# A change to a kernel

A Trainium2 kernel in raw Bass. Each change is traced through the code before it is run; then its result is given, and at the end why.

## The inputs

The reference program's inputs, by name, type and shape:

~~~text
L0_attn_x: float32 [4, 512, 128]
L0_attn_W_in: float32 [128, 128]
L0_attn_b_in: float32 [128]
L0_attn_log_A: float32 [128]
L0_attn_B_vec: float32 [128]
L0_attn_C: float32 [128, 128]
L0_attn_D: float32 [128]
L0_ffn_w_gate: float32 [352, 128]
L0_ffn_w_up: float32 [352, 128]
L0_ffn_w_down: float32 [128, 352]
L1_attn_Wq: float32 [128, 1024]
L1_attn_Wk: float32 [128, 1024]
L1_attn_Wv: float32 [128, 1024]
L1_attn_pre_proj: float32 [16, 16]
L1_attn_post_proj: float32 [16, 16]
L1_attn_mem_k: float32 [16, 16, 64]
L1_attn_mem_v: float32 [16, 16, 64]
L1_attn_Wo: float32 [1024, 128]
L1_attn_bo: float32 [128]
L1_ffn_w12: float32 [8, 256, 128]
L1_ffn_w3: float32 [8, 128, 128]
L1_ffn_shared_w1: float32 [512, 128]
L1_ffn_shared_w2: float32 [512, 128]
L1_ffn_shared_w3: float32 [128, 512]
L1_ffn_router_w: float32 [8, 128]
L1_ffn_expert_bias: float32 [8]
~~~

## The kernel

This version passes the check below. Parts that the changes do not touch are left out, as marked.

~~~python
import concourse.bass as bass
from concourse import mybir
from contextlib import ExitStack
F32 = mybir.dt.float32
I32 = mybir.dt.int32
BF16 = mybir.dt.bfloat16
ALU = mybir.AluOpType
ACT = mybir.ActivationFunctionType
AX = mybir.AxisListType
P = 128
B, T, D = 4, 512, 128
TT = T // P
FI, QB = 352, 16
FCH = [(0, 128), (128, 128), (256, 96)]
H, DH, MEM, TOPK = 16, 64, 16, 64
C = H * DH // P
HD = D + MEM
PART = P // H
PAIRS = P // PART * HD
NE, RH, SH = 8, 128, 4
UNITS = NE + SH
W = MEM + T
NT = [MEM + P * (t + 1) for t in range(TT)]
OFF = [sum(NT[:t]) for t in range(TT)]
STOT = sum(NT)
HEADS = B * H
TURNS = [(t, jt) for jt in range(TT) for t in range(jt, TT)]
DOWN = 2.0 ** -64
HIDDEN = -2.0 ** -4
LOW = -3e38
REST = 0x7FFFFFFF
TWO = 0x40000000
LEAST = 2.0 ** -126
WIN = 8
AIM = TOPK - 0.5
GAIN = 0.7
BELOW = -16.0
SAMPLE = (48, 128)
EPS = 1e-5
def mix_jobs():
    for i in range(2):
        for lo in range(0, PAIRS, 512):
            yield i, lo, min(PAIRS, lo + 512)
    yield 2, 0, 2 * D
ORDER = [(b, u) for pair in ((0, 1), (2, 3)) for us in (range(SH), range(SH, UNITS)) for b in pair for u in us]
def unit(i):
    return ORDER[i]
def last_unit(b):
    return ORDER.index((b, UNITS - 1))
def mixed_layers_kernel(nc, xT, W_in, b_in, log_A, B_vec, Cm, Dv, w_gate, w_up, w_down, WqT, WkT, WvT,
                        pre, post, memkT, memvT, Wo, bo, w12T, w3T, s1T, s2T, s3T, rwT, ebias, steer, outT):
    ctx = ExitStack()
    with ctx:
        def sb(name, shape, dt=F32):
            return ctx.enter_context(nc.sbuf_tensor(name, shape, dt))
        def pb(name, cols):
            return ctx.enter_context(nc.psum_tensor(name, [P, cols], F32))
        names = {}
        def sem(name):
            if name not in names:
                names[name] = ctx.enter_context(nc.semaphore(name))
            return names[name]
# ... lines 63 to 89 left out
        AT, G = per_head[0][:, :, 0:D], per_head[0][:, :, D:HD]
        Bw, UmT = per_head[1][:, :, 0:D], per_head[1][:, :, D:HD]
        um_turned = sb("um_turned", [P, H, MEM])
        heads_store = [nc.dram_tensor(f"heads_store{i}", [P, H * HD], F32, kind="Internal").ap() for i in range(2)]
        mixed_store = [nc.dram_tensor(f"mixed_store{i}", [P, PAIRS], F32, kind="Internal").ap() for i in range(2)]
# ... lines 95 to 114 left out
        Y = [sb(f"Y{i}", [P, W]) for i in range(2)]
        U_st = [turned[:, 3 + i, :].rearrange("p (t d) -> p t d", t=TT) for i in range(2)]
        PT = turned[:, 0:3, :].rearrange("p i n -> p (i n)")[:, 0:P * len(TURNS)]
# ... lines 118 to 125 left out
        def tiles_of(flat):
            return [flat[:, OFF[t]:OFF[t] + NT[t]] for t in range(TT)]
        y = [tiles_of(mixed_flat[:, STOT * i:STOT * i + STOT]) for i in range(2)]
        near = tiles_of(mixed_flat[:, 2 * STOT:3 * STOT])
        steer_s = sb("steer_s", [P, 6, TT])
        size = [sb(f"size{i}", [P, TT]) for i in range(2)]
        cf = [sb(f"cf{i}", [P, 5, TT]) for i in range(2)]
# ... lines 133 to 137 left out
        least = sb("least", [P, 1])
        over = [sb(f"over{i}", [P, TT]) for i in range(2)]
        unread = [sb(f"unread{i}", [P, STOT], BF16) for i in range(3)]
        away = sb("away", [P, TT])
        away2 = sb("away2", [P, TT])
        flips = sb("flips", [P, TT], I32)
# ... lines 144 to 146 left out
        pick = sb("pick", [P, TT, 2 * WIN])
# ... lines 148 to 157 left out
        RT = B * TT
# ... lines 159 to 184 left out
        loads = {
            "w_small": [(win_s[:, :], W_in), (c_s[:, :], Cm), (vecs[:, 0:1], b_in), (vecs[:, 1:2], log_A),
                        (vecs[:, 2:3], B_vec), (vecs[:, 3:4], Dv), (vecs[:, 4:5], bo), (steer_s[:, :, :], steer)],
            "w_fp4": [(wg_raw[:, i, 0:2, :], w[0:256, :].rearrange("(c p) d -> p c d", p=P))
                      for i, w in enumerate((w_gate, w_up))]
# ... lines 190 to 197 left out
        LOADED = {k: 16 * len(v) for k, v in loads.items()}
# ... lines 199 to 230 left out
        def _(pe):
# ... lines 232 to 264 left out
            def means(q, sequences):
                for b in sequences:
                    if q == 0:
                        pe.wait_ge(sem(f"x_loaded{b}"), 16)
                    else:
                        pe.wait_ge(sem("res_ready"), b + 1)
                    mm(quad[b], mean_w[:, :], xr[:, b, :], start=True, stop=True).then_inc(sem("ln_mean"), 1)
            def deviations(q):
                for b in range(B):
                    pe.wait_ge(sem("ln_sq"), B * q + b + 1)
                    for t in range(TT):
                        last = mm(quad[b][:, t:t + 1], sq[:, b, t * P:t * P + P], mean_w[:, 0:1], start=True, stop=True)
                    last.then_inc(sem("ln_var"), 1)
                for b in range(B):
                    pe.wait_ge(sem("ln_diag"), B * q + b + 1)
                    mm(quad[b], ones_w[:, :], diag[:, b, :], start=True, stop=True).then_inc(sem("ln_wide"), 1)
# ... lines 281 to 312 left out
            def gate_up(b, tiles):
                pe.wait_ge(sem("xqT_copied"), b + 1)
                for t in tiles:
                    i = TT * b + t
                    if i >= 2:
                        pe.wait_ge(sem("h_tok_done"), i - 1)
                    mm(quad[i % 2][:, 0:FI], sq[:, b, t * P:t * P + P], guT[:, 0, :], start=True, stop=True)
                    mm(quad[2 + i % 2][:, 0:FI], sq[:, b, t * P:t * P + P], guT[:, 1, :], start=True, stop=True).then_inc(sem("gu_done"), 1)
# ... lines 321 to 332 left out
            def mean3(b):
                pe.wait_ge(sem("res_ready"), B + b + 1)
                mm(ln3_bank[b], mean_w[:, :], xr[:, b, :], start=True, stop=True).then_inc(sem("ln_mean"), 1)
            def var3(b):
                pe.wait_ge(sem("ln_sq"), 2 * B + b + 1)
                for t in range(TT):
                    last = mm(ln3_bank[b][:, t:t + 1], sq[:, b, t * P:t * P + P], mean_w[:, 0:1], start=True, stop=True)
                last.then_inc(sem("ln_var"), 1)
            def wide3(b):
                pe.wait_ge(sem("ln_diag"), 2 * B + b + 1)
                mm(ln3_bank[b], ones_w[:, :], diag3[b], start=True, stop=True).then_inc(sem("ln_wide"), 1)
# ... lines 344 to 356 left out
            def keys(g):
                b, h = divmod(g, H)
                if g >= 4:
                    pe.wait_ge(sem("u_copied"), g - 3)
                elif g:
                    pe.wait_ge(sem("y_copied"), g)
                mm(bE[:, :], AT[:, h, :], xn[:, b, :], start=True, stop=True).then_inc(sem("y_done"), 1)
            def projected(g):
                b, h = divmod(g, H)
                pe.wait_ge(sem("y_copied"), min(g + 4, HEADS))
                for jt in range(TT):
                    done = mm(bE[:, jt * P:jt * P + P], xn[:, b, jt * P:jt * P + P], Bw[:, h, :], start=True, stop=True)
                done.then_inc(sem("projected"), 1)
# ... lines 370 to 387 left out
            def turn_weights(g):
                pe.wait_ge(sem("spread_ready"), g + 1)
                for k, (t, jt) in enumerate(TURNS):
                    a = MEM + jt * P
                    last = mm(bFGI[:, k * P:k * P + P], Ex[g % 2][:, t, a:a + P], spread[:, t, :], start=True, stop=True)
                last.then_inc(sem("turned_all"), 1)
# ... lines 394 to 406 left out
            def found(g):
                pe.wait_ge(sem("pick_ready"), g + 1)
                mm(hits_in, ones_w[:, 0:1], pick[:, :, :], start=True, stop=True).then_inc(sem("hits_ready"), 1)
            def turn_memory(b):
                pe.wait_ge(sem("mem_ready"), H * (b + 1))
                pe.wait_ge(sem("pt_copied"), H * (b + 1))
                for i in range(2):
                    for t in range(TT):
                        last = nc.tensor.transpose(bFGI[:, i * T + t * P:i * T + t * P + P], mem_w[:, t, 8 * i:8 * i + 8, :], ident[:, :])
                last.then_inc(sem("memT_done"), 1)
            def memory_values(b):
                pe.wait_ge(sem("memT_copied"), b + 1)
                for i in range(2):
                    last = mm(bH[:, :], Um[:, i, :], memT[:, i, :], start=False, stop=i == 1)
                last.then_inc(sem("att_done"), 1)
# ... lines 422 to 450 left out
            def mean4(b):
                pe.wait_ge(sem("sum_taken"), b + 1)
                mm(ln4_bank[b], mean_w[:, :], xr[:, b, :], start=True, stop=True).then_inc(sem("ln_mean"), 1)
            def var4(b):
                pe.wait_ge(sem("ln_sq"), 3 * B + b + 1)
                for t in range(TT):
                    last = mm(ln4_bank[b][:, t:t + 1], sq[:, b, t * P:t * P + P], mean_w[:, 0:1], start=True, stop=True)
                last.then_inc(sem("ln_var"), 1)
            def wide4(b):
                pe.wait_ge(sem("ln_diag"), 3 * B + b + 1)
                mm(ln4_bank[b], ones_w[:, :], diag4[b], start=True, stop=True).then_inc(sem("ln_wide"), 1)
            def route(b):
                pe.wait_ge(sem("ln_out"), 3 * B + b + 1)
                for t in range(TT):
                    last = mm(bE[:, (TT * b + t) * NE:(TT * b + t + 1) * NE], xn[:, b, t * P:t * P + P], rw_s[:, :], start=True, stop=True)
                last.then_inc(sem("route_done"), 1)
            def turn_gates(b):
                pe.wait_ge(sem("gates_ready"), b + 1)
                if b % 2:
                    pe.wait_ge(sem("gT_copied"), b)
                for t in range(TT):
                    last = mm(octo[4][0:3 * NE, t * P:t * P + P], gates[:, TT * b + t, :], ident_h[:, :], start=True, stop=True)
                last.then_inc(sem("gT_done"), 1)
# ... lines 474 to 488 left out
            def down4(i):
                b, u = unit(i)
                if u == 0 and b >= 2:
                    pe.wait_ge(sem("out_ready"), b - 1)
                pe.wait_ge(sem("mo_ready"), i + 1)
                w = s3_s[:, u, :] if u < SH else w3_s[:, u - SH, :]
                last = mm(octo[6 + b % 2], w, mo_h[:, i % 2, :], start=u == 0, stop=u == UNITS - 1)
                last.then_inc(sem("mo_down"), 1)
# ... lines 497 to 556 left out
        def _(act):
            cp = ACT.Copy
            jobs = enumerate(mix_jobs())
            def head_copies(i):
                for k in range(2):
                    for half in range(2):
                        act.wait_ge(sem(f"heads_done{half}"), 3 * i + k + 1)
                        nc.scalar.activation(per_head[i][:, 8 * k + half:8 * k + 8:2, 0:D], octo[4 + 2 * half + k].rearrange("p (h d) -> p h d", h=4), cp).then_inc(sem("heads_copied"), 1)
                for half in range(2):
                    act.wait_ge(sem(f"heads_done{half}"), 3 * i + 3)
                    nc.scalar.activation(per_head[i][:, half:H:2, D:HD], octo[4 + 2 * half][:, 0:C * MEM].rearrange("p (h m) -> p h m", h=C), cp).then_inc(sem("heads_copied"), 1)
            def mix_copy(k=1):
                for _ in range(k):
                    j, (i, lo, hi) = next(jobs)
                    act.wait_ge(sem("mix_done"), j + 1)
                    if i == 0:
                        last = nc.scalar.activation(turned_heads[0][:, lo:hi], bH[:, 0:hi - lo], cp, scale=float(DH) ** -0.5)
                    elif i == 1:
                        last = nc.scalar.activation(turned_heads[1][:, lo:hi], bH[:, 0:hi - lo], cp)
                    else:
                        last = nc.scalar.activation(Um[:, :, :], bI[:, 0:2 * P].rearrange("p (i d) -> p i d", i=2), cp)
                    last.then_inc(sem("mix_copied"), 1)
            def squares(q, sequences):
                for b in sequences:
                    act.wait_ge(sem("ln_xc"), B * q + b + 1)
                    nc.scalar.activation(sq[:, b, :], xc[:, b, :], ACT.Square).then_inc(sem("ln_sq"), 1)
            def diagonals(q, sequences=range(B)):
                for b in sequences:
                    to = diag3[b] if q == 2 else diag[:, b, :]
                    act.wait_ge(sem("ln_inv"), B * q + b + 1)
                    nc.scalar.activation(rstd[:, TT * b:TT * b + TT], rstd[:, TT * b:TT * b + TT], ACT.Sqrt)
                    act.drain()
                    for t in range(TT):
                        last = nc.scalar.activation(to[:, t * P:t * P + P], ident[:, :], cp, scale=rstd[:, TT * b + t:TT * b + t + 1])
                    last.then_inc(sem("ln_diag"), 1)
            act.wait_ge(sem("ident_ready"), 1)
            squares(0, range(B))
            diagonals(0)
            act.wait_ge(sem("w_small"), LOADED["w_small"])
            nc.scalar.activation(negA[:, :], vecs[:, 1:2], ACT.Exp).then_inc(sem("expA"), 1)
            act.wait_ge(sem("bB_ready"), 1)
            for b in range(B):
                act.wait_ge(sem("u_done"), b + 1)
                nc.scalar.activation(sq[:, b, :], quad[b], ACT.Identity, scale=vecs[:, 2:3], bias=bB[:, :]).then_inc(sem("scan_in_ready"), 1)
            head_copies(0)
            head_copies(1)
            squares(1, range(B))
            diagonals(1)
            for b in range(B):
                act.wait_ge(sem("xt_done"), b + 1)
                nc.scalar.activation(xc[:, b, :], quad[b], cp).then_inc(sem("x_tok_ready"), 1)
            act.wait_ge(sem("w4_turned"), 1)
            for i in range(2):
                nc.scalar.activation(guT[:, i, :], quad[i][:, 0:FI], cp)
            for k, (o, n) in enumerate(FCH):
                last = nc.scalar.activation(wdT[0:n, k, :], quad[2][0:n, k * P:k * P + D], cp)
            last.then_inc(sem("w4_copied"), 1)
            mix_copy(2)
            def silus(b, tiles):
                for i in (TT * b + t for t in tiles):
                    act.wait_ge(sem("gu_done"), i + 1)
                    nc.scalar.activation(hsilu[:, i % 2, :], quad[i % 2][:, 0:FI], ACT.Silu).then_inc(sem("hsilu_ready"), 1)
            for b in range(B):
                if b == 3:
                    silus(0, range(TT))
                act.wait_ge(sem("xqT_done"), b + 1)
                nc.scalar.activation(sq[:, b, :], octo[4 + b % 3], cp).then_inc(sem("xqT_copied"), 1)
                if b < 2:
                    mix_copy(2 - b)
            def hidden_copies(b):
                banks = (bE, bF, bG) if b < B - 1 else (bF, bG, bI)
                for k, (o, n) in enumerate(FCH):
                    act.wait_ge(sem("hqT_done"), 3 * b + k + 1)
                    nc.scalar.activation(hqT[0:n, b % 2, k, :], banks[k][0:n, :], cp).then_inc(sem("hqT_copied"), 1)
            def key_copy(g):
                act.wait_ge(sem("y_done"), g + 1)
                if g >= 2:
                    act.wait_ge(sem("s_done"), 3 * (g - 1))
                nc.scalar.activation(Y[g % 2][:, MEM:W], bE[:, :], cp).then_inc(sem("y_copied"), 1)
            def first_tally(g):
                act.wait_ge(sem("fetched"), TT * (g + 1))
                act.wait_ge(sem("thr0_ready"), g + 1)
                for t in range(2, TT):
                    last = nc.scalar.activation(unread[1][:, OFF[t]:OFF[t] + NT[t]], Sx[g % 2][:, t, 0:NT[t]], ACT.Sign, bias=cf[g % 2][:, 0, t:t + 1],
                                                accum_out=above[:, t:t + 1])
                last.then_inc(sem("tallied0_last"), 1)
            def tally(g):
                act.wait_ge(sem("nthr1_ready"), g + 1)
                for t in range(TT):
                    last = nc.scalar.activation(unread[0][:, OFF[t]:OFF[t] + NT[t]], Sx[g % 2][:, t, 0:NT[t]], ACT.Sign, bias=nthr[g % 2][0][:, t:t + 1],
                                                accum_out=signs[:, t:t + 1])
                last.then_inc(sem("tallied"), 1)
            def count(g):
                for t in (3, 2, 1, 0):
                    act.wait_ge(sem("y_ready"), TT * g + 4 - t)
                    last = nc.scalar.activation(unread[2][:, OFF[t]:OFF[t] + NT[t]], y[g % 2][t], ACT.Sign, bias=least[:, :],
                                                accum_out=over[g % 2][:, t:t + 1])
                last.then_inc(sem("counted"), 1)
            def weigh(g):
                if g >= 2:
                    act.wait_ge(sem("turned_all"), g - 1)
                    act.wait_ge(sem("mem_ready"), g - 1)
                act.wait_ge(sem("nmax_ready"), g + 1)
                for t in range(TT):
                    nc.scalar.activation(Ex[g % 2][:, t, 0:NT[t]], Sx[g % 2][:, t, 0:NT[t]], ACT.Exp,
                                         bias=nmax[g % 2][:, t:t + 1], scale=1 / DOWN).then_inc(sem("exp_done"), 1)
            def turned_copy(g):
                act.wait_ge(sem("turned_all"), g + 1)
                if g:
                    act.wait_ge(sem("pv_done"), g)
                nc.scalar.activation(PT, bFGI[:, 0:P * len(TURNS)], cp).then_inc(sem("pt_copied"), 1)
            def value_copy(g):
                act.wait_ge(sem("projected"), g + 1)
                if g >= 2:
                    act.wait_ge(sem("pv_done"), g - 1)
                nc.scalar.activation(U_st[g % 2], bE[:, :].rearrange("p (t d) -> p t d", t=TT), cp).then_inc(sem("u_copied"), 1)
            def memory_copies(b):
                act.wait_ge(sem("memT_done"), b + 1)
                nc.scalar.activation(memT, bFGI[:, 0:2 * T].rearrange("p (i n) -> p i n", i=2), cp).then_inc(sem("memT_copied"), 1)
            mix_copy(1)
            silus(1, (0, 1))
            for b in range(B):
                if b < B - 1:
                    silus(b + 1, (2, 3))
                if b == 2:
                    squares(2, (0,))
                if b < 2:
                    mix_copy(2)
                if b == 2:
                    diagonals(2, (0,))
                if b < B - 2:
                    silus(b + 2, (0, 1))
                if b == B - 1:
                    mix_copy(1)
                    key_copy(0)
                hidden_copies(b)
            def roots(first, end):
                act.wait_ge(sem("ln_inv"), 3 * B + end)
                rows = rstd[:, TT * first:TT * end]
                nc.scalar.activation(rows, rows, ACT.Sqrt).then_inc(sem("ln_root"), 1)
            for g in range(-2, HEADS + 1):
                if g == -1:
                    tally(0)
                if g + 3 < HEADS:
                    key_copy(g + 3)
                if 0 < g + 1 < HEADS:
                    tally(g + 1)
                if g == -1:
                    squares(2, (B - 1,))
                    act.wait_ge(sem("ln_inv"), 3 * B)
                    nc.scalar.activation(rstd[:, TT:], rstd[:, TT:], ACT.Sqrt).then_inc(sem("ln_root"), 1)
                if 0 <= g - 1:
                    turned_copy(g - 1)
                if g == HEADS:
                    squares(3, (2,))
                if 0 <= g + 1 < HEADS:
                    weigh(g + 1)
                if 0 <= g < HEADS:
                    value_copy(g)
                if g > 0 and g % H == 0:
                    memory_copies(g // H - 1)
                if 0 <= g + 1 < HEADS:
                    count(g + 1)
                if 0 <= g + 2 < HEADS:
# ... lines 721 to 746 left out
        def _(dve):
            V = nc.vector
            def quant_parts(view, n):
                g = n // QB
                rows = view.shape[0]
                return view.rearrange("p (g k) -> p g k", k=QB), qmax[0:rows, 0:g], qrec[0:rows, 0:g], qe[0:rows, 0:n], (rows, g, QB)
            def quant_scale(view, n):
                blocks, mx, rc, e, whole = quant_parts(view, n)
                V.tensor_reduce(mx, blocks, AX.X, ALU.max, apply_absolute_value=True)
                dve.drain()
                V.tensor_scalar(mx, mx, 1.0 / 6.0, 1e-12, ALU.mult, ALU.max)
                dve.drain()
                V.reciprocal(rc, mx)
                dve.drain()
                V.tensor_scalar(rc, rc, 1.0 - 2.0 ** -23, None, ALU.mult)
                dve.drain()
                V.tensor_tensor(blocks, blocks, rc.unsqueeze(2).broadcast_to(whole), ALU.mult)
                dve.drain()
            def quant_step(view, n):
                blocks, mx, rc, e, whole = quant_parts(view, n)
                V.tensor_scalar(e.bitcast(I32), view.bitcast(I32), 0x7F800000, None, ALU.bitwise_and)
                dve.drain()
                V.tensor_scalar(e, e, 1.0, 1.5 * 2.0 ** 22, ALU.max, ALU.mult)
                dve.drain()
            def quant_round(view, n):
                blocks, mx, rc, e, whole = quant_parts(view, n)
                V.tensor_tensor(view, view, e, ALU.add)
                dve.drain()
                V.tensor_tensor(view, view, e, ALU.subtract)
                dve.drain()
                return V.tensor_tensor(blocks, blocks, mx.unsqueeze(2).broadcast_to(whole), ALU.mult)
            def quantise(view, n):
                quant_scale(view, n)
                quant_step(view, n)
                return quant_round(view, n)
# ... lines 782 to 786 left out
            def centre(q, sequences):
                for b in sequences:
                    dve.wait_ge(sem("ln_mean"), B * q + b + 1)
                    V.tensor_tensor(xc[:, b, :], xr[:, b, :], quad[b], ALU.subtract).then_inc(sem("ln_xc"), 1)
            def deviation(q, b, bank):
                r = rstd[:, TT * b:TT * b + TT]
                dve.wait_ge(sem("ln_var"), B * q + b + 1)
                V.tensor_scalar(r, bank[:, 0:TT], EPS, None, ALU.add)
                dve.drain()
                V.reciprocal(r, r).then_inc(sem("ln_inv"), 1)
            def normed(q, b, bank):
                dve.wait_ge(sem("ln_wide"), B * q + b + 1)
                V.tensor_tensor(xn[:, b, :], xc[:, b, :], bank, ALU.mult).then_inc(sem("ln_out"), 1)
            def scale(q):
                for b in range(B):
                    deviation(q, b, quad[b])
                for b in range(B):
                    normed(q, b, quad[b])
# ... lines 805 to 808 left out
            dve.wait_ge(sem("expA"), 1)
            V.tensor_scalar(negA[:, :], negA[:, :], -1.0, None, ALU.mult)
            dve.drain()
            V.tensor_copy(decay[:, :], negA[:, :].broadcast_to((P, T)))
            dve.drain()
            for b in range(B):
                dve.wait_ge(sem("scan_in_ready"), b + 1)
                V.tensor_tensor_scan(xc[:, b, :], decay[:, :], sq[:, b, :], 0.0, ALU.mult, ALU.add).then_inc(sem("scan_done"), 1)
                V.scalar_tensor_tensor(xr[:, b, :], xn[:, b, :], vecs[:, 3:4], xr[:, b, :], ALU.mult, ALU.add)
            dve.drain()
            for b in range(B):
                dve.wait_ge(sem("y_ssm"), b + 1)
                V.tensor_tensor(xr[:, b, :], xr[:, b, :], octo[4 + b % 3], ALU.add).then_inc(sem("res_ready"), 1)
            def quantise_rows(i):
                quantise(wg_raw[:, i, 0:2, :].rearrange("p c d -> p (c d)"), 2 * D)
                dve.drain()
            def quantise_rest(i):
                quantise(wg_raw[0:96, i, 2, :], D)
                dve.drain()
            centre(1, range(B))
            dve.wait_ge(sem("w_fp4"), LOADED["w_fp4"])
            quantise_rows(0)
            for b in range(B):
                deviation(1, b, quad[b])
            quantise_rest(0)
            quantise_rest(1)
            for b in range(B):
                normed(1, b, quad[b])
            quantise_rows(1)
            quantise(wd_raw[:, :], FI).then_inc(sem("wq4_ready"), 1)
            dve.drain()
            def centre4(b):
                dve.wait_ge(sem("ln_mean"), 3 * B + b + 1)
                V.tensor_tensor(xc[:, b, :], xr[:, b, :], ln4_bank[b], ALU.subtract).then_inc(sem("ln_xc"), 1)
            def hidden(b, tiles):
                for t in tiles:
                    i = TT * b + t
                    dve.wait_ge(sem("hsilu_ready"), i + 1)
                    V.tensor_tensor(h_tok[b][:, t, :], hsilu[:, i % 2, :], quad[2 + i % 2][:, 0:FI], ALU.mult).then_inc(sem("h_tok_done"), 1)
            for b in range(B):
                dve.wait_ge(sem("x_tok_ready"), b + 1)
                quant_scale(xc[:, b, :], T)
                if b == 3:
                    hidden(0, (0, 1))
                quant_step(xc[:, b, :], T)
                if b == 3:
                    hidden(0, (2, 3))
                quant_round(xc[:, b, :], T).then_inc(sem("xq_ready"), 1)
                dve.drain()
            def down_add(b):
                dve.wait_ge(sem("down_done"), b + 1)
                V.tensor_tensor(xr[:, b, :], xr[:, b, :], (bE if b < B - 1 else bH)[:, :], ALU.add).then_inc(sem("res_ready"), 1)
            def centre3(b):
                dve.wait_ge(sem("ln_mean"), 2 * B + b + 1)
                V.tensor_tensor(xc[:, b, :], xr[:, b, :], ln3_bank[b], ALU.subtract).then_inc(sem("ln_xc"), 1)
            for b in range(B):
                h_all, n_all = h_tok[b].rearrange("p t f -> p (t f)"), TT * FI
                dve.drain()
                quant_scale(h_all, n_all)
                if b < B - 1:
                    hidden(b + 1, (0, 1))
                if b == 2:
                    centre3(0)
                if b == B - 1:
                    normed(2, 0, ln3_bank[0])
                quant_step(h_all, n_all)
                if b < B - 1:
                    hidden(b + 1, (2, 3))
                if b:
                    down_add(b - 1)
                if b == 2:
                    deviation(2, 0, ln3_bank[0])
                quant_round(h_all, n_all).then_inc(sem("hq_ready"), 1)
            dve.wait_ge(sem("w_moe"), LOADED["w_moe"])
            dve.wait_ge(sem("masks_ready"), 1)
            def free_for_fetch(g):
                if g >= 2:
                    dve.wait_ge(sem("exp_done"), TT * (g - 1))
                    dve.wait_ge(sem("counted"), g - 1)
            def fetch(g, tiles):
                for t in tiles:
                    if t != 1:
                        dve.wait_ge(sem("s_done"), 3 * g + (1, 0, 2, 3)[t])
                    V.tensor_tensor_reduce(out=Sx[g % 2][:, t, 0:NT[t]], in0=scores_in[t], in1=causal[:, W - NT[t]:W], scale=DOWN, scalar=LOW,
                                           op0=ALU.add, op1=ALU.max, accum_out=rmax[g % 2][:, t:t + 1]).then_inc(sem("fetched"), 1)
            def measure_first(g):
                dve.wait_ge(sem("fetched"), TT * g + 1)
                V.tensor_reduce(size[g % 2][:, 0:1], Sx[g % 2][:, 0, MEM:MEM + SAMPLE[0]], AX.X, ALU.add, apply_absolute_value=True)
            def measure_others(g):
                dve.wait_ge(sem("fetched"), TT * g + 4)
                V.tensor_reduce(size[g % 2][:, 1:TT], Sx[g % 2][:, 1:TT, MEM:MEM + SAMPLE[1]], AX.X, ALU.add,
                                apply_absolute_value=True).then_inc(sem("sized"), 1)
            def tally(g):
                dve.wait_ge(sem("thr0_ready"), g + 1)
                for t in range(2):
                    last = V.tensor_scalar(unread[1][:, OFF[t]:OFF[t] + NT[t]], Sx[g % 2][:, t, 0:NT[t]], cf[g % 2][:, 0, t:t + 1], 0.0, ALU.is_ge, ALU.add,
                                           accum_out=above[:, t:t + 1])
                last.then_inc(sem("tallied0"), 1)
            def flip(g):
                dve.wait_ge(sem("counted"), g + 1)
                V.tensor_tensor(away[:, :], over[g % 2][:, :], steer_s[:, 5, :], ALU.add).then_inc(sem("away_ready"), 1)
                dve.wait_ge(sem("away_ready"), g + 1)
                V.tensor_scalar(flips[:, :], away[:, :].bitcast(I32), REST, TWO, ALU.bitwise_or, ALU.bitwise_xor).then_inc(sem("flips_ready"), 1)
                dve.wait_ge(sem("flips_ready"), g + 1)
                for t in (3, 2, 1, 0):
                    dve.wait_ge(sem("y_ready"), TT * g + 4 - t)
                    V.tensor_scalar(near[t].bitcast(I32), y[g % 2][t].bitcast(I32), flips[:, t:t + 1], None, ALU.bitwise_xor).then_inc(sem("flipped"), 1)
            def nearest(g, tiles):
                for t in tiles:
                    dve.wait_ge(sem("flipped"), TT * g + 4 - t)
                    last = V.max(top[:, t, :], near[t])
                last.then_inc(sem("topped"), 1)
            def read_hits(g):
                dve.wait_ge(sem("hits_ready"), g + 1)
                with nc.allow_low_precision(reason="whole numbers up to 512"):
                    V.tensor_reduce(hits[:, TT:TT + 1], hits_in[:, :, 0:WIN], AX.XY, ALU.add).then_inc(sem("hits_added"), 1)
                    V.tensor_reduce(hits[:, 0:TT], hits_in, AX.X, ALU.add).then_inc(sem("hits_read"), 1)
            def redo_missed(g):
                dve.wait_ge(sem("hits_added"), g + 1)
                dve.wait_ge(sem("hits_read"), g + 1)
                with dve.If(dve.value_load(hits[0:1, TT:TT + 1]) < TT * P):
                    for t in range(TT):
                        V.match_replace(near[t], top[:, t, :], near[t], LOW)
                    with nc.allow_low_precision(reason="whole numbers up to 512"):
                        V.tensor_reduce(hits[:, TT + 1:TT + 2], hits[:, 0:TT], AX.X, ALU.add)
                    dve.drain()
                    for t in range(TT):
                        V.max(further[:, t, :], near[t])
                    dve.drain()
                    V.tensor_tensor(further[:, :, :], pick[:, :, WIN:2 * WIN], further[:, :, :], ALU.mult)
                    dve.drain()
                    V.tensor_reduce(vk_far[:, :], further[:, :, :], AX.X, ALU.add)
                    dve.drain()
                    V.tensor_tensor(vk[:, :], vk[:, :], vk_far[:, :], ALU.add)
                    dve.drain()
                    V.tensor_tensor(yk[:, :].bitcast(I32), vk[:, :].bitcast(I32), flips[:, :], ALU.bitwise_xor)
                    dve.drain()
                    with dve.If(dve.value_load(hits[0:1, TT + 1:TT + 2]) < TT * P):
                        for t in range(TT):
                            V.tensor_copy(near[t], y[g % 2][t])
                        dve.drain()
                        per_tile = [dve.value_load(hits[0:1, t:t + 1]) for t in range(TT)]
                        with dve.Fori(0, TOPK // WIN):
                            for t in range(TT):
                                with dve.If(per_tile[t] < P):
                                    V.max(top_all[:, :], near[t])
                                    dve.drain()
                                    V.tensor_copy(yk[:, t:t + 1], top_all[:, WIN - 1:WIN])
                                    V.match_replace(near[t], top_all[:, :], near[t], LOW)
                                    dve.drain()
            def keep(g):
                for t in range(TT):
                    dve.wait_ge(sem("exp_done"), TT * g + t + 1)
                    V.scalar_tensor_tensor(Ex[g % 2][:, t, 0:NT[t]], y[g % 2][t], yk[:, t:t + 1], Ex[g % 2][:, t, 0:NT[t]],
                                           ALU.is_ge, ALU.mult, accum_out=rsum[:, t:t + 1]).then_inc(sem("kept"), 1)
                dve.wait_ge(sem("kept"), TT * (g + 1))
                V.reciprocal(rinv[g % 2][:, :], rsum[:, :]).then_inc(sem("p_ready"), 1)
            def take_sum(b):
                dve.wait_ge(sem("att_done"), b + 1)
                V.scalar_tensor_tensor(xr[:, b, :], bH[:, :], vecs[:, 4:5], xr[:, b, :], ALU.add, ALU.add).then_inc(sem("sum_taken"), 1)
            def pick_tops(g):
                dve.wait_ge(sem("topped"), 2 * g + 2)
                V.tensor_tensor(picked_top[:, :, :], pick[:, :, 0:WIN], top[:, :, :], ALU.mult).then_inc(sem("top_picked"), 1)
            def add_tops(g):
                dve.wait_ge(sem("top_picked"), g + 1)
                V.tensor_reduce(vk[:, :], picked_top[:, :, :], AX.X, ALU.add).then_inc(sem("vk_ready"), 1)
            def last_kept(g):
                dve.wait_ge(sem("vk_ready"), g + 1)
                V.tensor_tensor(yk[:, :].bitcast(I32), vk[:, :].bitcast(I32), flips[:, :], ALU.bitwise_xor).then_inc(sem("yk_ready"), 1)
            for g in range(-2, HEADS):
                there, coming = 0 <= g, g + 2 < HEADS
                if there:
                    flip(g)
                    nearest(g, (3, 2))
                    nearest(g, (1, 0))
                    if g == 0:
                        for b in range(1, B):
                            normed(2, b, ln3_bank[b])
                    if g > H and g % H == 1:
                        take_sum(g // H - 1)
                    read_hits(g)
                if coming:
                    free_for_fetch(g + 2)
                    fetch(g + 2, (0,))
                if there:
                    pick_tops(g)
                if coming:
                    fetch(g + 2, (1,))
                if there:
                    add_tops(g)
                if coming:
                    fetch(g + 2, (2,))
                if there:
                    last_kept(g)
                if coming:
                    measure_first(g + 2)
                    fetch(g + 2, (3,))
                if there:
                    dve.wait_ge(sem("yk_ready"), g + 1)
                    redo_missed(g)
                if coming:
                    measure_others(g + 2)
                if g == -1:
                    centre3(B - 1)
                    for b in range(1, B):
                        deviation(2, b, ln3_bank[b])
                if there:
                    dve.wait_ge(sem("yk_ready"), g + 1)
                    keep(g)
                if coming:
                    tally(g + 2)
                if g == -2:
                    down_add(B - 1)
                    centre3(1)
                    centre3(2)
                if g == HEADS - 2:
                    centre4(0)
                    centre4(1)
                if g == HEADS - 1:
                    deviation(3, 0, ln4_bank[0])
                    deviation(3, 1, ln4_bank[1])
            def route(b):
                rows = slice(TT * b, TT * b + TT)
                V.tensor_tensor(sbias[:, rows, :], score[:, rows, :], eb_s[:, :].unsqueeze(1).broadcast_to((P, TT, NE)), ALU.add)
                dve.drain()
                other = sbias[:, rows, :].unsqueeze(2).broadcast_to((P, TT, NE, NE))
                mine = sbias[:, rows, :].unsqueeze(3).broadcast_to((P, TT, NE, NE))
                V.tensor_tensor(cmpg, other, mine, ALU.is_gt)
                V.tensor_tensor(cmpe, other, mine, ALU.is_equal)
                dve.drain()
                V.tensor_tensor(cmpe, cmpe, earlier[:, :, :].unsqueeze(1).broadcast_to((P, TT, NE, NE)), ALU.mult)
                dve.drain()
                V.tensor_tensor(cmpg, cmpg, cmpe, ALU.add)
                dve.drain()
                V.tensor_reduce(rank[:, :, :], cmpg, AX.X, ALU.add)
            def weigh_experts(b):
                rows = slice(TT * b, TT * b + TT)
                V.scalar_tensor_tensor(gate[:, :, :], rank[:, :, :], 2.0, score[:, rows, :], ALU.is_lt, ALU.mult)
                dve.drain()
                high, middle, low = (gates[:, rows, NE * i:NE * i + NE] for i in range(3))
                V.tensor_copy(high, gate[:, :, :])
                dve.drain()
                V.tensor_tensor(gate[:, :, :], gate[:, :, :], high, ALU.subtract)
                dve.drain()
                V.tensor_copy(middle, gate[:, :, :])
                dve.drain()
                V.tensor_tensor(low, gate[:, :, :], middle, ALU.subtract).then_inc(sem("gates_ready"), 1)
            def add_out(b):
                dve.wait_ge(sem("mo_down"), last_unit(b) + 1)
                V.tensor_tensor(xc[:, b, :], xr[:, b, :], octo[6 + b % 2], ALU.add).then_inc(sem("out_ready"), 1)
            def weigh_half(i):
                b, u = unit(i)
                dve.wait_ge(sem("mo_silu"), i + 1)
                if i >= 2:
                    dve.wait_ge(sem("mo_down"), i - 1)
                last = V.tensor_tensor(mo_h[:, i % 2, :], mo_s[:, i % 2, :], half_bank[i % 2][1], ALU.mult)
                if u >= SH:
                    dve.drain()
                    last = V.tensor_tensor(mo_h[:, i % 2, :], mo_h[:, i % 2, :], octo[4 + i % 2], ALU.mult)
                last.then_inc(sem("mo_ready"), 1)
            normed(3, 0, ln4_bank[0])
            normed(3, 1, ln4_bank[1])
            centre4(2)
            deviation(3, 2, ln4_bank[2])
            take_sum(B - 1)
            normed(3, 2, ln4_bank[2])
            for i in range(B * UNITS):
                weigh_half(i)
                if i == 0:
                    centre4(3)
                if i == 1:
                    deviation(3, 3, ln4_bank[3])
                if i == 3:
                    normed(3, 3, ln4_bank[3])
                if i == 5:
                    dve.wait_ge(sem("score_ready"), 1)
                for b in range(B):
# ... lines 1086 to 1094 left out
        def _(pool):
# ... lines 1096 to 1119 left out
            def stage_memory_keys(g):
                if g >= 2:
                    pool.wait_ge(sem("s_done"), 3 * (g - 1))
                Gp.tensor_copy(Y[g % 2][:, 0:MEM], G[:, g % H, :]).then_inc(sem("g_staged"), 1)
            def first_threshold(g):
                ph = g % 2
                pool.wait_ge(sem("sized"), g + 1)
                if g >= 2:
                    pool.wait_ge(sem("counted"), g - 1)
                Gp.tensor_tensor(cf[ph][:, :, :], size[ph][:, :].unsqueeze(1).broadcast_to((P, 5, TT)), steer_s[:, 0:5, :],
                                 ALU.mult).then_inc(sem("thr0_ready"), 1)
                Gp.tensor_scalar(nmax[ph][:, :], rmax[ph][:, :], -1 / DOWN, None, ALU.mult).then_inc(sem("nmax_ready"), 1)
            def second_threshold(g):
                ph = g % 2
                pool.wait_ge(sem("tallied0"), g + 1)
                pool.wait_ge(sem("tallied0_last"), g + 1)
                Gp.tensor_tensor(moved[:, :], above[:, :], cf[ph][:, 2, :], ALU.mult)
                pool.drain()
                Gp.tensor_tensor(nthr[ph][0][:, :], moved[:, :], cf[ph][:, 1, :], ALU.add).then_inc(sem("nthr1_ready"), 1)
                pool.drain()
                Gp.tensor_tensor(cf[ph][:, 4, :], nthr[ph][0][:, :], cf[ph][:, 4, :], ALU.add)
            def third_threshold(g):
                ph = g % 2
                pool.wait_ge(sem("tallied"), g + 1)
                Gp.tensor_tensor(moved[:, :], signs[:, :], cf[ph][:, 3, :], ALU.mult)
                pool.drain()
                Gp.tensor_tensor(nthr[ph][1][:, :], moved[:, :], cf[ph][:, 4, :], ALU.add)
                pool.drain().then_inc(sem("nthr2_ready"), 1)
            def shift(g):
                ph = g % 2
                if g >= 2:
                    pool.wait_ge(sem("kept"), TT * (g - 1))
                for t in (3, 2, 1, 0):
                    Gp.tensor_tensor(y[ph][t], Sx[ph][:, t, 0:NT[t]], nthr[ph][1][:, t:t + 1].broadcast_to((P, NT[t])), ALU.add).then_inc(sem("y_ready"), 1)
            def pick_last(g):
                pool.wait_ge(sem("away_ready"), g + 1)
                Gp.tensor_tensor(away2[:, :], away[:, :], away[:, :], ALU.mult)
                pool.drain()
                Gp.tensor_tensor(pick[:, :, :], odd2[:, :].unsqueeze(1).broadcast_to((P, TT, 2 * WIN)),
                                 away2[:, :].unsqueeze(2).broadcast_to((P, TT, 2 * WIN)), ALU.subtract)
                pool.drain()
                Gp.tensor_scalar(pick[:, :, :], pick[:, :, :], 0.0, None, ALU.is_equal).then_inc(sem("pick_ready"), 1)
            def spread_scale(g):
                b, h = divmod(g, H)
                r = rinv[g % 2]
                pool.wait_ge(sem("p_ready"), g + 1)
                if g:
                    pool.wait_ge(sem("turned_all"), g)
                Gp.tensor_tensor(spread[:, :, :], ident[:, :].unsqueeze(1).broadcast_to((P, TT, P)),
                                 r[:, :].unsqueeze(2).broadcast_to((P, TT, P)), ALU.mult).then_inc(sem("spread_ready"), 1)
                if h == 0 and b:
                    pool.wait_ge(sem("memT_done"), b)
                Gp.tensor_tensor(mem_w[:, :, h, :], Ex[g % 2][:, :, 0:MEM], r[:, :].unsqueeze(2).broadcast_to((P, TT, MEM)), ALU.mult).then_inc(sem("mem_ready"), 1)
            for g in range(-3, HEADS):
                if 0 <= g + 1 < HEADS:
                    second_threshold(g + 1)
                if g >= 0:
                    pick_last(g)
                if g + 3 < HEADS:
                    stage_memory_keys(g + 3)
                if 0 <= g + 1 < HEADS:
                    third_threshold(g + 1)
                    shift(g + 1)
                if 0 <= g + 2 < HEADS:
                    first_threshold(g + 2)
                if g == -1:
                    pool.wait_ge(sem("ln_root"), 1)
                    for b in range(1, B):
                        Gp.tensor_tensor(diag3[b].rearrange("p (t n) -> p t n", t=TT), ident[:, :].unsqueeze(1).broadcast_to((P, TT, P)),
                                         rstd[:, TT * b:TT * b + TT].unsqueeze(2).broadcast_to((P, TT, P)), ALU.mult).then_inc(sem("ln_diag"), 1)
                if g >= 0:
                    spread_scale(g)
            for b in range(B):
                pool.wait_ge(sem("ln_root"), max(b, 1) + 1)
                Gp.tensor_tensor(diag4[b].rearrange("p (t n) -> p t n", t=TT), ident[:, :].unsqueeze(1).broadcast_to((P, TT, P)),
                                 rstd[:, TT * b:TT * b + TT].unsqueeze(2).broadcast_to((P, TT, P)), ALU.mult).then_inc(sem("ln_diag"), 1)
def steering():
    from math import erfc, exp, pi, sqrt
    import numpy as np
    out = np.zeros((P, 6, TT), np.float32)
    for t in range(TT):
        for p in range(P):
            n = MEM + P * t + p + 1
            sigma = sqrt(pi / 2) / SAMPLE[min(t, 1)]
            out[p, 5, t] = NT[t] - 2 * min(n, TOPK) + 1
            if n <= TOPK:
                hidden = -HIDDEN * (SAMPLE[0] - 1 - p)
                out[p, 1, t] = -HIDDEN / 2 / hidden if hidden else -BELOW * sigma
                out[p, 0, t] = -out[p, 1, t]
                continue
            lo, hi = -8.0, 8.0
            for _ in range(60):
                z = (lo + hi) / 2
                lo, hi = (z, hi) if n * erfc(z / sqrt(2)) / 2 > AIM else (lo, z)
            slope = n * exp(-z * z / 2) / sqrt(2 * pi)
            step = sigma / slope
            half = GAIN * step / 2
            if t < 2:
                out[p, 0:3, t] = z * sigma, AIM * step - z * sigma, -step
            else:
                out[p, 0:3, t] = -z * sigma, (AIM - NT[t] / 2) * step - z * sigma, -step / 2
            out[p, 3:5, t] = -half, half * (2 * AIM - NT[t])
    return out
def kernel(**inputs):
    import numpy as np
    import concourse.bacc as bacc
    from concourse.bass_utils import run_bass_kernel_spmd
    a = {k: np.asarray(v) for k, v in inputs.items()}
    def col(x):
        return x.reshape(-1, 1)
    def chunked(w):
        return w.reshape(-1, P, w.shape[1]).transpose(1, 0, 2)
    def mem(m):
        return m.transpose(0, 2, 1).reshape(C, P, MEM).transpose(1, 0, 2)
    arrays = {
        "xT": a["L0_attn_x"].transpose(0, 2, 1), "W_in": a["L0_attn_W_in"], "b_in": col(a["L0_attn_b_in"]),
        "log_A": col(a["L0_attn_log_A"]), "B_vec": col(a["L0_attn_B_vec"]), "C": a["L0_attn_C"], "D": col(a["L0_attn_D"]),
        "w_gate": a["L0_ffn_w_gate"], "w_up": a["L0_ffn_w_up"], "w_down": a["L0_ffn_w_down"],
        "WqT": chunked(a["L1_attn_Wq"].T), "WkT": chunked(a["L1_attn_Wk"].T), "WvT": chunked(a["L1_attn_Wv"].T),
        "pre": a["L1_attn_pre_proj"], "post": a["L1_attn_post_proj"].T,
        "memkT": mem(a["L1_attn_mem_k"]), "memvT": mem(a["L1_attn_mem_v"]), "Wo": chunked(a["L1_attn_Wo"]), "bo": col(a["L1_attn_bo"]),
        "w12T": a["L1_ffn_w12"].transpose(2, 0, 1), "w3T": a["L1_ffn_w3"].transpose(2, 0, 1),
        "s1T": a["L1_ffn_shared_w1"].T, "s2T": a["L1_ffn_shared_w2"].T, "s3T": chunked(a["L1_ffn_shared_w3"].T),
        "rwT": a["L1_ffn_router_w"].T, "ebias": a["L1_ffn_expert_bias"].reshape(1, NE),
        "steer": steering(),
    }
    nc = bacc.Bacc("TRN2", target_bir_lowering=False, num_devices=1)
    feeds, args = {}, []
    for name, v in arrays.items():
        v = np.ascontiguousarray(v)
        feeds[f"in_{name}"] = v
        args.append(nc.dram_tensor(f"in_{name}", v.shape, mybir.dt.from_np(v.dtype), kind="ExternalInput").ap())
    args.append(nc.dram_tensor("outT", (B, D, T), F32, kind="ExternalOutput").ap())
    mixed_layers_kernel(nc, *args)
    r = run_bass_kernel_spmd(nc, [feeds], core_ids=[0])
    return np.ascontiguousarray(r.results[0]["outT"].transpose(0, 2, 1))
~~~

## The check

Each version is built for the chip and then run in the instruction-level simulator with its race detector on. The run must end, and the outputs must be finite and agree with the reference within bounds. A version can fail by a data race, a semaphore race, a deadlock, NaN or inf, wrong values, a read of memory that it has not written, or a refusal by the build. The simulator fills memory that was never written with NaN and refuses most reads of bytes that still belong to an earlier tile.

## Change 1, to the kernel above

~~~diff
--- before.py
+++ after.py
@@ -636,7 +636,7 @@
             def first_tally(g):
                 act.wait_ge(sem("fetched"), TT * (g + 1))
                 act.wait_ge(sem("thr0_ready"), g + 1)
-                for t in range(2, TT):
+                for t in range(3, TT):
                     last = nc.scalar.activation(unread[1][:, OFF[t]:OFF[t] + NT[t]], Sx[g % 2][:, t, 0:NT[t]], ACT.Sign, bias=cf[g % 2][:, 0, t:t + 1],
                                                 accum_out=above[:, t:t + 1])
                 last.then_inc(sem("tallied0_last"), 1)
@@ -900,13 +900,15 @@
                                 apply_absolute_value=True).then_inc(sem("sized"), 1)
             def tally(g):
                 dve.wait_ge(sem("thr0_ready"), g + 1)
-                for t in range(2):
+                for t in range(3):
                     last = V.tensor_scalar(unread[1][:, OFF[t]:OFF[t] + NT[t]], Sx[g % 2][:, t, 0:NT[t]], cf[g % 2][:, 0, t:t + 1], 0.0, ALU.is_ge, ALU.add,
                                            accum_out=above[:, t:t + 1])
                 last.then_inc(sem("tallied0"), 1)
             def flip(g):
                 dve.wait_ge(sem("counted"), g + 1)
-                V.tensor_tensor(away[:, :], over[g % 2][:, :], steer_s[:, 5, :], ALU.add).then_inc(sem("away_ready"), 1)
+                for t in (3, 2, 1, 0):
+                    last = V.tensor_scalar(away[:, t:t + 1], over[g % 2][:, t:t + 1], steer_s[:, 5, t:t + 1], None, ALU.add)
+                last.then_inc(sem("away_ready"), 1)
                 dve.wait_ge(sem("away_ready"), g + 1)
                 V.tensor_scalar(flips[:, :], away[:, :].bitcast(I32), REST, TWO, ALU.bitwise_or, ALU.bitwise_xor).then_inc(sem("flips_ready"), 1)
                 dve.wait_ge(sem("flips_ready"), g + 1)
@@ -967,6 +969,7 @@
                 dve.wait_ge(sem("att_done"), b + 1)
                 V.scalar_tensor_tensor(xr[:, b, :], bH[:, :], vecs[:, 4:5], xr[:, b, :], ALU.add, ALU.add).then_inc(sem("sum_taken"), 1)
             def pick_tops(g):
+                dve.wait_ge(sem("pick_ready"), g + 1)
                 dve.wait_ge(sem("topped"), 2 * g + 2)
                 V.tensor_tensor(picked_top[:, :, :], pick[:, :, 0:WIN], top[:, :, :], ALU.mult).then_inc(sem("top_picked"), 1)
             def add_tops(g):
@@ -986,21 +989,16 @@
                             normed(2, b, ln3_bank[b])
                     if g > H and g % H == 1:
                         take_sum(g // H - 1)
+                    pick_tops(g)
                     read_hits(g)
+                    add_tops(g)
                 if coming:
                     free_for_fetch(g + 2)
                     fetch(g + 2, (0,))
                 if there:
-                    pick_tops(g)
-                if coming:
-                    fetch(g + 2, (1,))
-                if there:
-                    add_tops(g)
-                if coming:
-                    fetch(g + 2, (2,))
-                if there:
                     last_kept(g)
                 if coming:
+                    fetch(g + 2, (1, 2))
                     measure_first(g + 2)
                     fetch(g + 2, (3,))
                 if there:
@@ -1214,7 +1212,7 @@
             slope = n * exp(-z * z / 2) / sqrt(2 * pi)
             step = sigma / slope
             half = GAIN * step / 2
-            if t < 2:
+            if t < 3:
                 out[p, 0:3, t] = z * sigma, AIM * step - z * sigma, -step
             else:
                 out[p, 0:3, t] = -z * sigma, (AIM - NT[t] / 2) * step - z * sigma, -step / 2
~~~

### Trace

1. Hunks in order.
 - `first_tally` (ACT): loop shrinks to t = 3. It touches `unread[1]`, `above`, and `tallied0_last`.
 - DVE `tally`: loop grows to t = 0, 1, 2. It touches the same buffers, and `tallied0`.
 - `flip`: one `tensor_tensor` on `away` [P, 4] becomes four `tensor_scalar` on [P, 1] columns, t = 3..0. The last increments `away_ready`.
 - `pick_tops`: gains a wait on `pick_ready` >= g+1.
 - DVE main loop: `pick_tops` goes before `read_hits`, `add_tops` goes right after it, and `last_kept` follows fetch 0. Fetches 1 and 2 come after `last_kept`.
 - `steering`: rows 0:3 of tile t = 2 take the first formula.

2. Coverage of `above`. DVE writes columns 0, 1, 2 and ACT writes column 3, so all four are written. `last` in `first_tally` is bound by the single trip t = 3. The pool reads `above` after `tallied0` >= g+1 and `tallied0_last` >= g+1. Each semaphore still rises once per head, and `last` sits on the last DVE instruction of a queue the Trainium skill calls strict FIFO (the VectorE queue, on its PSUM page). The write of column 2 comes before that last instruction's own place only in the sense that t = 2 is now itself the last, so its completion carries the increment.

3. Does DVE read tile 2 of `Sx` before it is fetched? `tally(g+2)` follows `measure_others(g+2)`, which waits `fetched` >= TT*(g+2)+4. For g = -2 that is 4, for g = 10 it is 52, and for the last coming g = 61 it is 256. All four fetches of that head have completed by then. `cf[...][:, 0, 2:3]` is covered by `thr0_ready` >= g+1 inside `tally`.

4. Can DVE overwrite `above[:, 2]` while the pool still reads the previous head? `tally(g+2)` waits `thr0_ready` >= g+3, set by `first_threshold(g+2)`. In pool iteration g, `second_threshold(g+1)` comes earlier, and its read of `above` is followed by `pool.drain()`. So the old counts are consumed before the new write. At g = -1: `second_threshold(0)` precedes `first_threshold(1)`, and DVE `tally(1)` waits for value 2.

5. Tile 2 of `unread[1]` leaves ACT for DVE entirely. Offsets with NT = 144, 272, 400, 528 are OFF = 0, 144, 416, 816. DVE covers 0..815 and ACT covers 816..1343, with no common byte. The printed lines show no reader. The `Sx` slot is refilled by DVE itself in `fetch(g+4)`, behind `counted` >= g+3, which ACT raises only after `y_ready` from the pool, and the pool had by then waited `tallied0` >= g+3, the increment that ends this read. ACT and pool readers are covered by `exp_done` and by `counted`, since `count` waits for `y_ready`, which follows the pool's read.

6. Does the threshold algebra fit the new counter? The DVE form counts x >= threshold, so row 0 must be +zσ. `nthr` becomes size × (-step × count + AIM × step - zσ), which is minus (zσ + (count - AIM) × step). The ACT form has signs = 2 × count - NT with row 2 = -step/2 and row 1 = (AIM - NT/2) × step - zσ, giving the same number. Tile 2 now has both the DVE counter and the `t < 3` row, and tile 3 keeps both ACT forms.

 The branch `n <= TOPK` ends in `continue`. At t = 2 the smallest n is 16+256+1 = 273, so it is never taken there. Rows 3:5 serve `third_threshold`, which turns the counts of ACT's second `tally` into the next threshold; that `tally` still runs over all TT tiles with Sign, and the rows are unchanged. Masked columns are far below either threshold, so they count as no in one form and as -1 in the other. An exact tie differs by half a count, which only moves a search threshold.

7. `flip` operands. `over[g % 2][:, t:t + 1]` is [P, 1], `steer_s[:, 5, t:t + 1]` is a [P, 1] fp32 pointer scalar in SBUF, and the second scalar is None with one op. The kernel's `V.tensor_scalar(near..., flips[:, t:t + 1], None, ...)` has that shape, and the VectorE page of the Trainium skill allows a [P, 1] scalar at its own dtype. `steer_s` arrives with `w_small`, which ACT awaited before `expA`, and DVE awaited `expA`. It is not produced by a preceding DVE instruction, so no stale scalar arises.

8. Do the first three column writes of `away` reach their readers? Only column 0, the last, carries the increment. The DVE queue is strict FIFO, and the skill's held-instruction rule describes starts, so the point worth testing is completion. All four use the same start quadrant and size, on one in-order datapath. A count that follows the last output therefore follows the earlier outputs. DVE `flips` and the pool's `pick_last` both wait `away_ready` >= g+1, which still rises once per head.

9. Is `away` overwritten under the pool's read? `flip(g+1)` follows `read_hits(g)`, which waits `hits_ready` >= g+1. PE raises it after `pick_ready` >= g+1, and the pool raises that after two drains past the read of `away`. Closed for all four small writes. For `over`: ACT `count(g+2)` needs `y_ready` of head g+2, and `shift(g+2)` waits `kept` >= TT*(g+1), which comes after `flip(g)`.

10. Could the early `pick_tops` read stale `pick`? Formerly `hits_ready` implied the pool had finished. Now the call stands before `read_hits`, but the added `pick_ready` >= g+1 names the pool's final write. For g = 0 the value is 1, for g = 63 it is 64. `topped` >= 2g+2 is met by the two `nearest` calls: 2 at g = 0, 128 at g = 63.

11. Does that new wait form a cycle? `pick_last(g)` needs `away_ready` g+1, already issued by `flip(g)`. Ahead of it the pool runs `second_threshold(g+1)`, needing `tallied0` g+2 from DVE `tally(g+1)` in iteration g-1, and ACT's matching tally. `read_hits(g)` already depended on this same chain through PE `found(g)`. Nothing on DVE moved behind it that the chain needs.

12. Reuse of `pick`, `picked_top`, `vk`, `yk`. The pool rewrites `pick` for g+1 only after `away_ready` g+2, from `flip(g+1)`. By then `add_tops(g)` has awaited `top_picked`, `read_hits(g)` has awaited PE's read, and the conditional in `redo_missed` reads before a drain. `add_tops` waits `top_picked`; `last_kept` waits `vk_ready`; both `redo_missed` and `keep` wait `yk_ready`. `yk` of head g-1 was last read in `keep(g-1)`, which waits `kept` TT*g. `read_hits` between the two touches `hits` and not these buffers.

13. Fetch order. It is still 0, 1, 2, 3. Tile 1 has no wait of its own but stands behind tile 0's wait `s_done` >= 3g+1. Tile 2 waits 3g+2, and tile 3 waits 3g+3. `measure_first` wants `fetched` >= TT*g+1 and now runs after tile 2, as before. The score production on PE is left out, but `last_kept` in front of fetch 1 depends only on DVE work already issued, so PE can only see fetch 1 later.

14. Weighing. No fault was found. The riskiest new access is the read of `pick` before `read_hits`, closed by `dve.wait_ge(sem("pick_ready"), g + 1)`. Next is `away` with its single increment, closed by in-order DVE work. The tile 2 move is matched on ACT, DVE and in `steering`. The forecast is a pass, with a small residue for left-out lines.

Verdict before the run: it passes the check (chance of passing: 91 in 100).

### Result

The version passed the check. It also gave the right result on a Trainium2 chip.

## Why change 1 passed

A near version failed with a data race:

~~~text
RaceCondition: Single-core race (core 0)
READ(pick) without proper synchronization with prior op WRITE(pick) which is Pool instruction #44, but this READ is only synchronized with Pool instructions through #38.
Prior Instruction I-16220 :  PL TensorScalarPtr out=[dt.float32@pick_set:[[64, 128], [1, 64]]] in=[dt.float32@pick_set:[[64, 128], [1, 64]], 0] op0=AluOpType.is_equal reverse0=False op1=AluOpType.bypass reverse1=False apply_transpose=False is_tensor_scalar_addr=False is_scalar_tensor_tensor=False is_tensor_tensor_scan=False negate_second_output=False  update:S[pick_ready]++1
[cut]
~~~

From that version to this one:

~~~diff
--- before.py
+++ after.py
@@ -970,4 +970,5 @@
                 V.scalar_tensor_tensor(xr[:, b, :], bH[:, :], vecs[:, 4:5], xr[:, b, :], ALU.add, ALU.add).then_inc(sem("sum_taken"), 1)
             def pick_tops(g):
+                dve.wait_ge(sem("pick_ready"), g + 1)
                 dve.wait_ge(sem("topped"), 2 * g + 2)
                 V.tensor_tensor(picked_top[:, :, :], pick[:, :, 0:WIN], top[:, :, :], ALU.mult).then_inc(sem("top_picked"), 1)
@@ -1212,5 +1213,5 @@
             step = sigma / slope
             half = GAIN * step / 2
-            if t < 2:
+            if t < 3:
                 out[p, 0:3, t] = z * sigma, AIM * step - z * sigma, -step
             else:
~~~

The move puts `pick_tops(g)` ahead of `read_hits(g)`. Before, `read_hits` came first and waited `hits_ready` >= g+1. PE raises that only after `pick_ready` >= g+1, so the DVE read of `pick` was ordered behind the pool's last write through PE.

With the call moved, the wait on `topped` names only DVE work. The added `dve.wait_ge(sem("pick_ready"), g + 1)` replaces the lost edge. `pick_ready` rises once per head, on the pool's `is_equal` write.

The near version lacks that line. Its message names the pool write with `op0=AluOpType.is_equal` and `update:S[pick_ready]++1` as Pool instruction #44, and says the read was synchronised only through #38. It does not print the reading instruction; that is likely the `tensor_tensor` in `pick_tops`.

The near version also keeps `if t < 2:`, which leaves tile 2 of `steering` in the Sign form while DVE counts it with `is_ge`. The race does not depend on that hunk, and its effect on values is not run.

The deciding rule, that a cross-engine read needs a wait covering the producer's completion, comes from the message and agrees with the Trainium skill's account of engines that synchronise only through semaphores. The passing version also gave the right result on the chip.

The trace in hindsight. The forecast was right. Step 10 decided it: it saw that `hits_ready` had implied the pool was finished, and that the new `pick_ready` wait, 1 at g = 0 and 64 at g = 63, takes its place. Step 11 rightly found no cycle. Step 6 covered the other line in which the near version differs. 

The pass settles for the checker the doubt in step 8, which inferred completion of four `away` columns from in-order DVE work under one increment; the chip run agrees. Step 13 touched the left-out score production on PE but leaned only on printed waits.

To carry over. When a read moves ahead of a wait that had ordered it indirectly through a third engine, check that a wait covering the producer's completion, direct or through another engine, with the right count for each trip, still stands before the read.
